# A change to a kernel

A Trainium2 kernel in raw Bass. Each change is traced through the code before it is run; then its result is given, and at the end why.

## The inputs

From the reference program:

~~~python
kernel_name = 'mk_seq_postln_d1_jaxref_r8_99b0c4'
~~~

The reference program's inputs, by name, type and shape:

~~~text
L0_attn_input_embeds: bfloat16 [8, 256, 128]
L0_attn_Wq: bfloat16 [1024, 128]
L0_attn_bq: bfloat16 [1024]
L0_attn_Wk: bfloat16 [1024, 128]
L0_attn_bk: bfloat16 [1024]
L0_attn_Wv: bfloat16 [1024, 128]
L0_attn_bv: bfloat16 [1024]
L0_attn_Wo: bfloat16 [128, 1024]
L0_attn_bo: bfloat16 [128]
L0_ffn_gate_w: float32 [128, 8]
L0_ffn_w1: float32 [8, 128, 64]
L0_ffn_b1: float32 [8, 64]
L0_ffn_w2: float32 [8, 64, 128]
L0_ffn_b2: float32 [8, 128]
~~~

## The kernel

This version passes the check below. Parts that the changes do not touch are left out, as marked.

~~~python
from contextlib import ExitStack
import concourse.bass as bass
import numpy as np
from concourse import mybir
ALU = mybir.AluOpType
ACT = mybir.ActivationFunctionType
BF16 = mybir.dt.bfloat16
F32 = mybir.dt.float32
U32 = mybir.dt.uint32
AX_X = mybir.AxisListType.X
P = 128
S = 256
HID = 128
NH = 16
DH = 64
NB = 8
TOK = NB * S
UH = 8
UNITS = NB * NH // UH
QT = S // P
EXPERTS = 8
EH = 64
NE = EXPERTS * EH // P
TC = 512
TT = TC // P
TILES = TOK // P
ROPE_BASE = 10000.0
EPS = 1e-5
M_ROW = 64
ROPE_DMAS = 8
def postln_block(nc, x, xT, wq, wk, wv, wo, bq, bk, bv, bo, gate_w, w1, b1, w2, b2,
                 cos, sin, ident, expert_of, expert_id, out):
    with ExitStack() as ctx:
        def sb(name, shape, dt):
            return ctx.enter_context(nc.sbuf_tensor(name, shape, dt))
        def sem(name):
            return ctx.enter_context(nc.semaphore(name))
        xT_sb = sb("xT_sb", [HID, TOK], BF16)
        x_sb = sb("x_sb", [P, TILES, HID], BF16)
        wqk_sb = sb("wqk_sb", [HID, 2, 8, P], BF16)
        wv_sb = sb("wv_sb", [HID, NH * DH], BF16)
        wo_sb = sb("wo_sb", [P, 8, HID], BF16)
        bqk_sb = sb("bqk_sb", [P, 2, 8], BF16)
# ... lines 44 to 49 left out
        cos_sb = sb("cos_sb", [P, S], BF16)
        sin_sb = sb("sin_sb", [P, S], BF16)
        id_sb = sb("id_sb", [P, P], BF16)
        raw = sb("raw", [P, 2, 2, 2, 2, S], BF16)
        by_cos = sb("by_cos", [P, 2, 2, 2, 2, S], BF16)
        by_sin = sb("by_sin", [P, 2, 2, 2, 2, S], BF16)
# ... lines 56 to 64 left out
        oT_sb = sb("oT_sb", [P, QT, 8, P], BF16)
        attn = sb("attn", [P, QT, HID], BF16)
        res = sb("res", [P, QT, HID], BF16)
        cen = sb("cen", [P, QT, HID], BF16)
# ... lines 69 to 73 left out
        rs1 = sb("rs1", [P, QT], F32)
        half_b = sb("half_b", [P, QT], BF16)
        mhalf = sb("mhalf", [P, TT], F32)
        x1 = sb("x1", [P, TILES, HID], BF16)
        x1T = sb("x1T", [HID, TOK], BF16)
# ... lines 79 to 117 left out
        def bank(name):
            return ctx.enter_context(nc.psum_tensor(name, [P, 512], F32))
        ps_s = [bank(f"ps_s{i}") for i in range(2)]
        ps_t = [bank(f"ps_t{i}") for i in range(2)]
        ps_o = [bank(f"ps_o{i}") for i in range(2)]
        ps_m = [bank(f"ps_m{i}") for i in range(2)]
        in_x = sem("in_x")
        in_rest = sem("in_rest")
# ... lines 126 to 131 left out
        pad_zero = sem("pad_zero")
        split_step = sem("split_step")
        proj_ready = sem("proj_ready")
        raw_ready = sem("raw_ready")
        sin_ready = sem("sin_ready")
        cos_ready = sem("cos_ready")
        rope_ready = sem("rope_ready")
        qk_in = [sem(f"qk_in{i}") for i in range(4)]
        m_in = [sem(f"m_in{i}") for i in range(2)]
        v_proj = sem("v_proj")
        v_ready = sem("v_ready")
        s_ready = sem("s_ready")
        max_done = sem("max_done")
# ... lines 145 to 152 left out
        norm_done = sem("norm_done")
        oT_psum = sem("oT_psum")
        oT_ready = sem("oT_ready")
        wo_done = sem("wo_done")
        ln_step = sem("ln_step")
        sd_ready = sem("sd_ready")
        x1T_psum = sem("x1T_psum")
        x1T_ready = sem("x1T_ready")
        logits_ready = sem("logits_ready")
        g_step = sem("g_step")
# ... lines 163 to 168 left out
        hs_ready = sem("hs_ready")
        y_ready = sem("y_ready")
        z_step = sem("z_step")
        rs2_ready = sem("rs2_ready")
        y_out = sem("y_out")
        stored = [sem(f"stored{i}") for i in range(2)]
        LN_STEPS = 12
        G_STEPS = 16
        Z_STEPS = 4
        block = ctx.enter_context(nc.Block())
        def need(eng, s, value):
            if isinstance(value, int) and value <= 0:
                return
            eng.wait_ge(s, value)
        def run(eng, slot):
            for T in range(-3, 1):
                slot(T, 0)
            with eng.Fori(0, 3) as it:
                for T in range(1, 5):
                    slot(T, it)
            for T in range(13, 17):
                slot(T, 0)
        def n(it, per_unit, units, more=0):
            return it * (4 * per_unit) + (per_unit * units + more)
        def has(T):
            return dict(attend=0 <= T < UNITS, maxima=0 <= T + 1 < UNITS, value=0 <= T + 2 < UNITS,
                        project=0 <= T + 3 < UNITS, close=T >= 2 and T % 2 == 0)
        @block.sync
        def _(sp):
            sp.dma_start(xT_sb[:, 0:TC], xT[:, 0:TC]).then_inc(in_x, 16)
            sp.dma_start(wqk_sb[:, 0], wq).then_inc(in_x, 16)
            sp.dma_start(wqk_sb[:, 1], wk).then_inc(in_x, 16)
            sp.dma_start(bqk_sb[:, 0], bq).then_inc(in_x, 16)
            sp.dma_start(bqk_sb[:, 1], bk).then_inc(in_x, 16)
            sp.dma_start(cos_sb[:], cos).then_inc(in_x, 16)
            sp.dma_start(sin_sb[:], sin).then_inc(in_x, 16)
            sp.dma_start(xT_sb[:, TC:TOK], xT[:, TC:TOK]).then_inc(in_rest, 16)
            sp.dma_start(wv_sb[:], wv).then_inc(in_rest, 16)
            sp.dma_start(wo_sb[:], wo).then_inc(in_rest, 16)
            sp.dma_start(bv_sb[:], bv).then_inc(in_rest, 16)
            sp.dma_start(bo_sb[:], bo).then_inc(in_rest, 16)
            sp.dma_start(id_sb[:], ident).then_inc(in_rest, 16)
            sp.dma_start(x_sb[:], x).then_inc(in_rest, 16)
            def slot(T, it):
                s = has(T)
                if s["maxima"]:
                    u = T + 1
                    need(sp, mT_ready, n(it, 1, u, 1))
                    if T in (-1, 0):
                        sp.wait_ge(pad_ready, 1 if T == -1 else 4)
                    dst = qk[M_ROW:M_ROW + 2, u % 4, 0, :, :]
                    sp.dma_start(dst, mT_sb[:, u % 2, :]).then_inc(m_in[u % 2], 16)
                if s["project"]:
                    u = T + 3
                    need(sp, rope_ready, n(it, 2, u, 2))
                    for g in range(4):
                        for half in range(2):
                            for_g = roped[32 * g:32 * g + 32, u % 2, half].rearrange("p a j s -> p (a j) s")
                            to = qk[32 * half:32 * half + 32, u % 4, :, :, :].rearrange(
                                "p a (j g) s -> p (a j) g s", g=4)[:, :, g, :]
                            sp.dma_start(to, for_g).then_inc(qk_in[u % 4], 16)
                if T == -3:
                    sp.dma_start(w1_sb[:], w1).then_inc(in_late, 16)
                    sp.dma_start(g_sb[:], gate_w).then_inc(in_late, 16)
                    for i in range(3):
                        sp.dma_start(b2_sb[8 * i:8 * i + 8, :], b2).then_inc(in_late, 16)
                    sp.dma_start(b1_sb[:], b1).then_inc(in_late, 16)
                    sp.dma_start(w2_sb[:], w2).then_inc(in_late, 16)
                    sp.dma_start(exp_of[:], expert_of).then_inc(in_late, 16)
                    sp.dma_start(exp_id[:], expert_id).then_inc(in_late, 16)
            run(sp, slot)
            for tc in range(TOK // TC):
                sp.wait_ge(y_out, tc + 1)
                sp.dma_start(out[:, TT * tc:TT * tc + TT, :], y_sb[:, tc % 2]).then_inc(stored[tc % 2], 16)
            for i in range(2):
                sp.wait_ge(stored[i], 16 * (TOK // TC // 2))
        @block.tensor
        def _(pe):
            read_out = [None, None]
            def take(i, reader, value):
                if read_out[i] is not None:
                    pe.wait_ge(*read_out[i])
                read_out[i] = (reader, value)
            pe.wait_ge(in_x, 7 * 16)
            def project(u, g, a, it):
                take(a, raw_ready, n(it, 4, u, 2 * g + a + 1))
                tok = it * (2 * S) + (u // 2) * S
                for half in range(2):
                    chunk = 4 * (u % 2) + 2 * g + half
                    mm = nc.tensor.matmul(ps_m[a][:, half * S:half * S + S], wqk_sb[:, a, chunk, :],
                                          xT_sb[:, bass.ds(tok, S)], start=True, stop=True)
                mm.then_inc(proj_ready, 1)
            def value(u, c, it):
                take(c, v_ready, n(it, 2, u, c + 1))
                tok = it * (2 * S) + (u // 2) * S + (u % 2) * P
                nc.tensor.matmul(ps_m[c][:], xT_sb[:, bass.ds(tok, P)], wv_sb[:, c * 512:c * 512 + 512],
                                 start=True, stop=True).then_inc(v_proj, 1)
            def maxima(u, h, it):
                if h == 0:
                    need(pe, qk_in[u % 4], it * (16 * ROPE_DMAS) + 16 * ROPE_DMAS * (u // 4 + 1))
                need(pe, max_done, n(it, UH, u, h - 1))
                for t in range(QT):
                    mm = nc.tensor.matmul(ps_s[h % 2][:, t * S:t * S + S],
                                          qk[0:DH, u % 4, 0, h, t * P:t * P + P],
                                          qk[0:DH, u % 4, 1, h, :], start=True, stop=True)
                mm.then_inc(s_ready, 1)
            def turn_maxima(u, it):
                take(0, mT_ready, n(it, 1, u, 1))
                pe.wait_ge(parts_ready, n(it, 1, u, 1))
                nc.tensor.transpose(ps_m[0][0:32, 0:P // 2].bitcast(BF16),
                                    m_parts[:, u % 2].rearrange("p a h t -> p (a h t)"),
                                    id_sb[:]).then_inc(mT_psum, 1)
            def scores(u, h, it):
                if h == 0:
                    need(pe, m_in[u % 2], it * 32 + 16 * (u // 2 + 1))
                need(pe, exp_done, n(it, UH, u, h - 1))
                for c in range(QT):
                    mm = nc.tensor.matmul(ps_t[h % 2][:, c * S:c * S + S],
                                          qk[:, u % 4, 1, h, c * P:c * P + P],
                                          qk[:, u % 4, 0, h, :], start=True, stop=True)
                mm.then_inc(t_ready, 1)
            def times_v(u, h, it):
                pe.wait_ge(exp_done, n(it, UH, u, h + 1))
                if h == 0:
                    pe.wait_ge(v_ready, n(it, 2, 2 * (u // 2), 4))
                if h % 2 == 0:
                    need(pe, norm_done, n(it, 4, u, h // 2 - 1))
                head = UH * (u % 2) + h
                for t in range(QT):
                    for c in range(QT):
                        col = (DH + 1) * (2 * (h % 2) + t)
                        mm = nc.tensor.matmul(ps_o[(h // 2) % 2][:, col:col + DH + 1],
                                              probs[:, h % 4, c, t * P:t * P + P],
                                              v_sb[:, (u // 2) % 2, c, head, :],
                                              start=(c == 0), stop=(c == QT - 1))
                mm.then_inc(pv_done, 1)
            def turn_o(b, t, it):
                take(t, oT_ready, it * 4 + 2 * b + t + 1)
                pe.wait_ge(norm_done, n(it, 4, 2 * b, 8))
                for c in range(8):
                    mm = nc.tensor.transpose(ps_m[t][:, 64 * c:64 * c + 64].bitcast(BF16),
                                             o_sb[:, b % 2, t, 2 * c:2 * c + 2, :].rearrange("p h d -> p (h d)"),
                                             id_sb[:])
                mm.then_inc(oT_psum, 1)
            def out_proj(b, it):
                take(0, ln_step, it * (2 * LN_STEPS) + LN_STEPS * b + 1)
                pe.wait_ge(oT_ready, it * 4 + 2 * b + 2)
                for t in range(QT):
                    for c in range(8):
                        mm = nc.tensor.matmul(ps_m[0][:, t * HID:t * HID + HID], oT_sb[:, t, c, :],
                                              wo_sb[:, c, :], start=(c == 0), stop=(c == 7))
                mm.then_inc(wo_done, 1)
            def turn_x1(b, it):
                take(1, x1T_ready, it * 2 + b + 2)
                pe.wait_ge(ln_step, it * (2 * LN_STEPS) + LN_STEPS * b + 11)
                for t in range(QT):
                    mm = nc.tensor.transpose(ps_m[1][:, 64 * t:64 * t + 64].bitcast(BF16),
                                             cen[:, t, :], id_sb[:])
                mm.then_inc(x1T_psum, 1)
            def slot(T, it):
                s = has(T)
                if T == -2:
                    pe.wait_ge(in_rest, 7 * 16)
                if T == -1:
                    pe.wait_ge(bv_ready, 1)
                    take(0, out_bias_ready, 1)
                    for c in range(8):
                        nc.tensor.matmul(ps_m[0][:, 0:HID], bv_rep[:, c, :], wo_sb[:, c, :],
                                         start=(c == 0), stop=False)
                    nc.tensor.matmul(ps_m[0][:, 0:HID], ones_row[:], bo_sb[:],
                                     start=False, stop=True).then_inc(bias_ready, 1)
                for i in range(UH):
                    if s["maxima"] and i < 4:
                        maxima(T + 1, 2 * i, it)
                    if s["attend"]:
                        scores(T, i, it)
                    if s["maxima"] and i < 4:
                        maxima(T + 1, 2 * i + 1, it)
                    if i < 2 and 0 <= T - 1:
                        times_v(T - 1, UH - 2 + i, it)
                    if i >= 2 and s["attend"]:
                        times_v(T, i - 2, it)
                    if s["project"] and 1 <= i <= 4:
                        project(T + 3, (i - 1) // 2, (i - 1) % 2, it)
                    if s["close"]:
                        b = (T - 2) // 2
                        if i in (2, 3):
                            turn_o(b, i - 2, it)
                        if i == 4:
                            out_proj(b, it)
                    if s["maxima"] and i == 5:
                        turn_maxima(T + 1, it)
                    if s["value"] and i >= 6:
                        value(T + 2, i - 6, it)
                if s["close"]:
                    turn_x1((T - 2) // 2, it)
            for T in range(-3, 1):
                slot(T, 0)
            with pe.Fori(0, 3) as it:
                pe.wait_ge(x1T_ready, it * 2 + 1)
                read_out[:] = [(v_ready, n(it, 2, 2, 1)), (v_ready, n(it, 2, 2, 2))]
                for T in range(1, 5):
                    slot(T, it)
            read_out[:] = [(v_ready, 2 * 14 + 1), (x1T_ready, 7)]
            for T in range(13, 17):
                slot(T, 0)
            take(0, g_step, 2)
            pe.wait_ge(x1T_ready, NB + 1)
            pe.wait_ge(split_step, 15)
            pe.wait_ge(in_late, 9 * 16)
            for t in range(TILES):
                for part in range(3):
                    mm = nc.tensor.matmul(ps_m[0][:, t * EXPERTS:(t + 1) * EXPERTS], x1T[:, t * P:t * P + P],
                                          g_p[:, part, :], start=(part == 0), stop=(part == 2))
            mm.then_inc(logits_ready, 1)
            def hidden(k):
                tc, c = k // NE, k % NE
                need(pe, gelu_done, k - 1)
                for part in range(3):
                    mm = nc.tensor.matmul(ps_t[k % 2][:], w1_p[:, part, c * P:c * P + P],
                                          x1T[:, tc * TC:tc * TC + TC], start=(part == 0), stop=(part == 2))
                mm.then_inc(h_ready, 1)
            def spread_weights(k):
                tc, c = k // NE, k % NE
                need(pe, hs_ready, k - 1)
                nc.tensor.matmul(ps_s[k % 2][:], exp_of[:, c, :], wtT[:, tc * TC:tc * TC + TC],
                                 start=True, stop=True).then_inc(w_ready, 1)
            def experts_out(tc, t):
                if t == 0:
                    pe.wait_ge(hs_ready, NE * (tc + 1))
                    need(pe, z_step, Z_STEPS * (tc - 2) + 1)
                y = ps_o[tc % 2][:, t * HID:t * HID + HID]
# ... lines 401 to 410 left out
            for i in range(2):
                take(i, wtT_ready, i + 1)
                pe.wait_ge(g_step, G_STEPS)
                for t in range(TILES // 2):
                    mm = nc.tensor.transpose(ps_m[i][0:24, 64 * t:64 * t + 64].bitcast(BF16),
                                             wt_p[:, 8 * i + t].rearrange("p a e -> p (a e)"), id_sb[:])
                mm.then_inc(wtT_psum, 1)
            pe.wait_ge(wtT_ready, 2)
            for k in range(NE * TOK // TC):
                if k >= 2:
# ... lines 421 to 427 left out
        def _(act):
            act.wait_ge(consts_ready, 1)
            def read_proj(u, g, a, it):
                act.wait_ge(proj_ready, n(it, 4, u, 2 * g + a + 1))
                if g == 0 and a == 0:
                    need(act, rope_ready, n(it, 2, u - 2, 2))
                for half in range(2):
                    chunk = 4 * (u % 2) + 2 * g + half
                    last = nc.scalar.activation(raw[:, u % 2, g, a, half, :], ps_m[a][:, half * S:half * S + S],
                                                ACT.Identity, bias=bqk[:, a, chunk:chunk + 1])
                last.then_inc(raw_ready, 1)
            def read_value(u, c, it):
                act.wait_ge(v_proj, n(it, 2, u, c + 1))
                nc.scalar.copy(v_sb[:, (u // 2) % 2, u % 2, UH * c:UH * c + UH, 0:DH],
                               ps_m[c][:].rearrange("p (h d) -> p h d", d=DH)).then_inc(v_ready, 1)
            def exp(u, h, it):
                act.wait_ge(t_ready, n(it, UH, u, h + 1))
                need(act, pv_done, n(it, UH, u, h - 3))
                nc.scalar.activation(probs[:, h % 4].rearrange("p c s -> p (c s)"), ps_t[h % 2][:], ACT.Exp,
                                     scale=DH ** -0.5).then_inc(exp_done, 1)
            def slot(T, it):
                s = has(T)
                for i in range(UH):
                    if s["attend"]:
                        exp(T, i, it)
                    if s["project"] and 1 <= i <= 4:
                        read_proj(T + 3, (i - 1) // 2, (i - 1) % 2, it)
                    if s["value"] and i >= 6:
                        read_value(T + 2, i - 6, it)
            run(act, slot)
            act.wait_ge(g_step, 2)
            nc.scalar.activation(g_e[:], g_sh[:], ACT.Exp).then_inc(g_exp, 1)
            act.wait_ge(in_late, 9 * 16)
            for k in range(NE * TOK // TC):
                act.wait_ge(h_ready, k + 1)
                need(act, hs_ready, k - 2)
                nc.scalar.activation(hg[:, k % 3, :], ps_t[k % 2][:], ACT.Gelu,
                                     bias=b1_sb[:, k % NE:k % NE + 1]).then_inc(gelu_done, 1)
        @block.gpsimd
        def _(pool):
            def times_sin(u, g, it):
                pool.wait_ge(raw_ready, n(it, 4, u, 2 * g + 2))
                need(pool, rope_ready, n(it, 2, u - 2, g + 1))
                nc.gpsimd.tensor_tensor(
                    by_sin[:, u % 2, g].rearrange("p a h s -> p (a h) s"),
                    raw[:, u % 2, g].rearrange("p a h s -> p (a h) s"),
                    sin_sb[:].unsqueeze(1).broadcast_to([P, 4, S]), ALU.mult).then_inc(sin_ready, 1)
            splits = [0]
            def step(ins):
                splits[0] += 1
                ins.then_inc(split_step, 1)
                pool.wait_ge(split_step, splits[0])
            def split(whole, rest, parts):
                step(nc.gpsimd.tensor_copy(parts(0), whole))
                step(nc.gpsimd.tensor_tensor(rest, whole, parts(0), ALU.subtract))
                step(nc.gpsimd.tensor_copy(parts(1), rest))
                step(nc.gpsimd.tensor_tensor(rest, rest, parts(1), ALU.subtract))
                step(nc.gpsimd.tensor_copy(parts(2), rest))
            def slot(T, it):
                s = has(T)
                if s["close"]:
                    b = (T - 2) // 2
                    def sqrt_var():
                        pool.wait_ge(ln_step, it * (2 * LN_STEPS) + LN_STEPS * b + 9)
                        nc.gpsimd.tensor_tensor(sd1[:], ve1[:], half_b[:], ALU.pow).then_inc(sd_ready, 1)
                if s["project"]:
                    times_sin(T + 3, 0, it)
                    times_sin(T + 3, 1, it)
                if s["close"]:
                    sqrt_var()
                if T == -1:
                    pool.wait_ge(in_late, 9 * 16)
                    split(w1_sb[:], w1_r[:], lambda i: w1_p[:, i, :])
                    split(g_sb[:], g_r[:], lambda i: g_p[:, i, :])
                    split(b2_sb[:], b2_r[:], lambda i: b2_p[:, i, :])
            pool.wait_ge(consts_ready, 1)
            run(pool, slot)
            for tc in range(TOK // TC):
                pool.wait_ge(z_step, Z_STEPS * (tc + 1))
                nc.gpsimd.tensor_tensor(rs2[:], ve2[:], mhalf[:], ALU.pow).then_inc(rs2_ready, 1)
        @block.vector
        def _(dve):
            dve.wait_ge(in_x, 7 * 16)
            nc.vector.tensor_copy(bqk[:], bqk_sb[:])
            nc.vector.memset(half_b[:], 0.5).then_inc(x1T_ready, 1)
            nc.vector.memset(mhalf[:], -0.5)
            nc.vector.memset(ones_row[:], 1.0)
            nc.vector.memset(v_sb[:].rearrange("p b c h d -> p (b c h) d")[:, :, DH:DH + 1], 1.0).then_inc(consts_ready, 1)
            dve.wait_ge(in_rest, 7 * 16)
            nc.vector.tensor_copy(bv_rep[:], bv_sb[:].unsqueeze(2).broadcast_to([P, 8, P])).then_inc(bv_ready, 1)
            def pad(i):
                nc.vector.memset(qk[M_ROW:P, i].rearrange("p a h s -> p (a h s)").bitcast(U32), 0).then_inc(pad_zero, 1)
                dve.wait_ge(pad_zero, i + 1)
                nc.vector.memset(qk[M_ROW:M_ROW + 2, i, 1], 1.0).then_inc(pad_ready, 1)
            def times_cos(u, g, it):
                dve.wait_ge(raw_ready, n(it, 4, u, 2 * g + 2))
                nc.vector.tensor_tensor(
                    by_cos[:, u % 2, g].rearrange("p a h s -> p (a h) s"),
                    raw[:, u % 2, g].rearrange("p a h s -> p (a h) s"),
                    cos_sb[:].unsqueeze(1).broadcast_to([P, 4, S]), ALU.mult).then_inc(cos_ready, 1)
            def rope(u, g, it):
                dve.wait_ge(cos_ready, n(it, 2, u, g + 1))
                dve.wait_ge(sin_ready, n(it, 2, u, g + 1))
                if g == 0:
                    w = 16 * ROPE_DMAS * ((u - 2) // 4 + 1)
                    need(dve, qk_in[(u - 2) % 4], it * (16 * ROPE_DMAS) + w)
                r, c, s = roped[:, u % 2, :, :, g, :], by_cos[:, u % 2, g], by_sin[:, u % 2, g]
                nc.vector.tensor_tensor(r[:, 0], c[:, :, 0, :], s[:, :, 1, :], ALU.subtract)
                nc.vector.tensor_tensor(r[:, 1], c[:, :, 1, :], s[:, :, 0, :], ALU.add).then_inc(rope_ready, 1)
            def row_maxima(u, h, it):
                dve.wait_ge(s_ready, n(it, UH, u, h + 1))
                nc.vector.tensor_reduce(row_max[:, u % 2, h, :], ps_s[h % 2][:].rearrange("p (t s) -> p t s", s=S),
                                        AX_X, ALU.max, negate=True).then_inc(max_done, 1)
            def max_parts(u, it):
                dve.wait_ge(max_done, n(it, UH, u, UH))
                need(dve, mT_psum, n(it, 1, u - 2, 1))
                nc.vector.tensor_copy(m_parts[:, u % 2, 0], row_max[:, u % 2]).then_inc(hi_ready, 1)
                dve.wait_ge(hi_ready, n(it, 1, u, 1))
                nc.vector.tensor_tensor(m_parts[:, u % 2, 1], row_max[:, u % 2], m_parts[:, u % 2, 0],
                                        ALU.subtract).then_inc(parts_ready, 1)
            def read_mT(u, it):
                dve.wait_ge(mT_psum, n(it, 1, u, 1))
                w = 16 * ((u - 2) // 2 + 1)
                need(dve, m_in[u % 2], it * 32 + w)
                nc.vector.tensor_copy(mT_sb[:, u % 2, :], ps_m[0][0:32, 0:P // 2].bitcast(BF16)).then_inc(mT_ready, 1)
            def normalise(u, pair, it):
                dve.wait_ge(pv_done, n(it, UH, u, 2 * pair + 2))
                o = ps_o[pair % 2][:, 0:4 * (DH + 1)].rearrange("p (k d) -> p k d", d=DH + 1)
                nc.vector.reciprocal(r_sum[:, pair % 2, :], o[:, :, DH]).then_inc(sum_inv, 1)
                dve.wait_ge(sum_inv, n(it, 4, u, pair + 1))
                b = u // 2
                head = UH * (u % 2) + 2 * pair
                nc.vector.tensor_tensor(
                    o_sb[:, b % 2, :, head:head + 2, :].rearrange("p t h d -> p h t d"),
                    o[:, :, 0:DH].rearrange("p (h t) d -> p h t d", t=QT),
                    r_sum[:, pair % 2, :].rearrange("p (h t) -> p h t", t=QT).unsqueeze(3).broadcast_to([P, 2, QT, DH]),
                    ALU.mult).then_inc(norm_done, 1)
            def read_oT(b, t, it):
                dve.wait_ge(oT_psum, it * 4 + 2 * b + t + 1)
                nc.vector.tensor_copy(oT_sb[:, t].rearrange("p c s -> p (c s)"),
                                      ps_m[t][:].bitcast(BF16)).then_inc(oT_ready, 1)
            def ln_one(b, it, part):
                base = LN_STEPS * b
                def to(k):
                    dve.wait_ge(ln_step, it * (2 * LN_STEPS) + base + k)
                if part == 0:
                    dve.wait_ge(wo_done, it * 2 + b + 1)
                    nc.vector.tensor_tensor(attn[:], ps_m[0][:, 0:QT * HID].rearrange("p (t d) -> p t d", d=HID),
                                            out_bias[:].unsqueeze(1).broadcast_to([P, QT, HID]),
                                            ALU.add).then_inc(ln_step, 1)
                elif part == 1:
                    to(1)
                    nc.vector.tensor_tensor(res[:], attn[:], x_sb[:, bass.ds(it * 4 + QT * b, QT), :],
                                            ALU.add).then_inc(ln_step, 1)
                    to(2)
                    nc.vector.bn_stats(st1[:, 0, :], res[:, 0, :]).then_inc(ln_step, 1)
                    to(3)
                    nc.vector.bn_stats(st1[:, 1, :], res[:, 1, :]).then_inc(ln_step, 1)
                    nc.vector.bn_aggr(mv1[:, 0, :], st1[:, 0, :]).then_inc(ln_step, 1)
                    to(5)
                    nc.vector.tensor_copy(mv1b[:, 0, :], mv1[:, 0, :]).then_inc(ln_step, 1)
                    nc.vector.bn_aggr(mv1[:, 1, :], st1[:, 1, :]).then_inc(ln_step, 1)
                    to(7)
                    nc.vector.tensor_copy(mv1b[:, 1, :], mv1[:, 1, :]).then_inc(ln_step, 1)
                    to(8)
                    nc.vector.tensor_scalar(ve1[:], mv1b[:, :, 1], EPS, None, ALU.add).then_inc(ln_step, 1)
                else:
                    for t in range(QT):
                        last = nc.vector.tensor_scalar(attn[:, t, :], res[:, t, :], mv1b[:, t, 0:1], None, ALU.subtract)
                    dve.wait_ge(sd_ready, it * 2 + b + 1)
                    nc.vector.reciprocal(rs1[:], sd1[:]).then_inc(ln_step, 1)
                    to(10)
                    for t in range(QT):
                        last = nc.vector.tensor_scalar(cen[:, t, :], attn[:, t, :], rs1[:, t:t + 1], None, ALU.mult)
                    last.then_inc(ln_step, 1)
                    to(11)
                    nc.vector.tensor_copy(x1[:, bass.ds(it * 4 + QT * b, QT), :], cen[:]).then_inc(ln_step, 1)
            def read_x1T(b, it):
                dve.wait_ge(x1T_psum, it * 2 + b + 1)
                nc.vector.tensor_copy(x1T[:, bass.ds(it * (2 * S) + b * S, S)],
                                      ps_m[1][:, 0:P].bitcast(BF16)).then_inc(x1T_ready, 1)
            def slot(T, it):
                s = has(T)
                b = (T - 2) // 2
                if T == -1:
                    dve.wait_ge(bias_ready, 1)
                    nc.vector.tensor_copy(out_bias[:], ps_m[0][:, 0:HID]).then_inc(out_bias_ready, 1)
                    dve.wait_ge(out_bias_ready, 1)
                for i in range(UH):
                    if s["maxima"] and i < 4:
                        row_maxima(T + 1, 2 * i, it)
                        row_maxima(T + 1, 2 * i + 1, it)
                    if s["close"] and i in (3, 4):
                        read_oT(b, i - 3, it)
                    if s["maxima"] and i == 4:
                        max_parts(T + 1, it)
                    if i == 1 and T - 1 >= 0:
                        normalise(T - 1, 3, it)
                    if s["attend"] and i in (3, 5, 7):
                        normalise(T, (i - 3) // 2, it)
                    if s["project"] and i in (3, 5):
                        times_cos(T + 3, (i - 3) // 2, it)
                    if s["close"] and i == 5:
                        ln_one(b, it, 0)
                    if s["maxima"] and i == 5:
                        read_mT(T + 1, it)
                    if s["close"] and i == 5:
                        ln_one(b, it, 1)
                    if s["project"] and i in (6, 7):
                        rope(T + 3, i - 6, it)
                if T == -3:
                    pad(0)
                if T == -2:
                    for i in range(1, 4):
                        pad(i)
                if s["close"]:
                    ln_one(b, it, 2)
                    read_x1T(b, it)
            run(dve, slot)
            link = [0]
            def gate(ins):
                link[0] += 1
                ins.then_inc(g_step, 1)
                dve.wait_ge(g_step, link[0])
            def over_experts(a):
                return a.unsqueeze(2).broadcast_to([P, TILES, EXPERTS])
            dve.wait_ge(logits_ready, 1)
            logits = ps_m[0][:, 0:TILES * EXPERTS].rearrange("p (t e) -> p t e", e=EXPERTS)
            gate(nc.vector.tensor_reduce(g_mx[:], logits, AX_X, ALU.max))
            gate(nc.vector.tensor_tensor(g_sh[:], logits, over_experts(g_mx[:]), ALU.subtract))
            dve.wait_ge(g_exp, 1)
            gate(nc.vector.tensor_reduce(g_sum[:], g_e[:], AX_X, ALU.add))
            gate(nc.vector.reciprocal(g_rs[:], g_sum[:]))
            gate(nc.vector.tensor_tensor(gates[:], g_e[:], over_experts(g_rs[:]), ALU.mult))
            for t in range(TILES):
                last = nc.vector.max(out=top_v[:, t, :], in_=gates[:, t, :])
# ... lines 664 to 681 left out
            for i in range(2):
                dve.wait_ge(wtT_psum, i + 1)
                nc.vector.tensor_copy(wtT[:, i * 1024:i * 1024 + 1024],
                                      ps_m[i][0:24, :].bitcast(BF16)).then_inc(wtT_ready, 1)
            def weigh(k):
                tc, c = k // NE, k % NE
                dve.wait_ge(w_ready, k + 1)
                dve.wait_ge(gelu_done, k + 1)
                need(dve, y_ready, tc - 1)
                nc.vector.tensor_tensor(hs[:, tc % 2, c, :], hg[:, k % 3, :], ps_s[k % 2][:],
                                        ALU.mult).then_inc(hs_ready, 1)
            def ln_two(tc):
                base = Z_STEPS * tc
                dve.wait_ge(y_ready, tc + 1)
                y = ps_o[tc % 2][:].rearrange("p (t d) -> p t d", d=HID)
                nc.vector.tensor_tensor(z[:, tc % 2], y, x1[:, TT * tc:TT * tc + TT, :], ALU.add).then_inc(z_step, 1)
                dve.wait_ge(z_step, base + 1)
                for t in range(TT):
                    last = nc.vector.bn_stats(st2[:, t, :], z[:, tc % 2, t, :])
                last.then_inc(z_step, 1)
                dve.wait_ge(z_step, base + 2)
                for t in range(TT):
                    last = nc.vector.bn_aggr(mv2[:, t, :], st2[:, t, :])
                last.then_inc(z_step, 1)
                dve.wait_ge(z_step, base + 3)
                nc.vector.tensor_scalar(ve2[:], mv2[:, :, 1], EPS, None, ALU.add).then_inc(z_step, 1)
                dve.wait_ge(rs2_ready, tc + 1)
                need(dve, stored[tc % 2], 16 * (tc // 2))
                for t in range(TT):
                    last = nc.vector.tensor_scalar(y_sb[:, tc % 2, t, :], z[:, tc % 2, t, :], mv2[:, t, 0:1],
                                                   rs2[:, t:t + 1], ALU.subtract, ALU.mult)
                last.then_inc(y_out, 1)
            for k in range(NE * TOK // TC):
                weigh(k)
# ... lines 716 to 719 left out
def kernel(L0_attn_input_embeds, L0_attn_Wq, L0_attn_bq, L0_attn_Wk, L0_attn_bk, L0_attn_Wv, L0_attn_bv,
# ... lines 721 to 726 left out
    def by_half(w):
        w = np.asarray(w)
        w = w.reshape(4, 4, 2, 32, -1).transpose(4, 0, 2, 1, 3)
        return np.ascontiguousarray(w.reshape(w.shape[0], 8, P))
    inv_freq = (1.0 / ROPE_BASE ** (np.arange(0, DH, 2, dtype=np.float32) / np.float32(DH))).astype(np.float32)
    angle = np.arange(S, dtype=np.float32)[None, :] * np.tile(inv_freq, 4)[:, None]
# ... lines 733 to 737 left out
    arrays = {
# ... lines 739 to 757 left out
        "expert_id": np.tile(np.arange(EXPERTS, dtype=np.float32), (P, 1)),
    }
    nc = bacc.Bacc("TRN2", target_bir_lowering=False, num_devices=1)
    args = {k: nc.dram_tensor(f"in_{k}", v.shape, mybir.dt.from_np(v.dtype), kind="ExternalInput").ap()
            for k, v in arrays.items()}
    out = nc.dram_tensor("out", (P, TILES, HID), F32, kind="ExternalOutput").ap()
# ... lines 764 to 768 left out
~~~

## The check

Each version is built for the chip and then run in the instruction-level simulator with its race detector on. The run must end, and the outputs must be finite and agree with the reference within bounds. A version can fail by a data race, a semaphore race, a deadlock, NaN or inf, wrong values, a read of memory that it has not written, or a refusal by the build. The simulator fills memory that was never written with NaN and refuses most reads of bytes that still belong to an earlier tile.

## Change 1, to the kernel above

~~~diff
--- before.py
+++ after.py
@@ -26,6 +26,8 @@
 TILES = TOK // P
 ROPE_BASE = 10000.0
 EPS = 1e-5
+EARLY = 3
+PROJECT_AT = (0, 0, 1, 1)
 M_ROW = 64
 ROPE_DMAS = 8
 def postln_block(nc, x, xT, wq, wk, wv, wo, bq, bk, bv, bo, gate_w, w1, b1, w2, b2,
@@ -135,6 +137,7 @@
         raw_ready = sem("raw_ready")
         sin_ready = sem("sin_ready")
         cos_ready = sem("cos_ready")
+        cos1_ready = sem("cos1_ready")
         rope_ready = sem("rope_ready")
         qk_in = [sem(f"qk_in{i}") for i in range(4)]
         m_in = [sem(f"m_in{i}") for i in range(2)]
@@ -172,9 +175,14 @@
         rs2_ready = sem("rs2_ready")
         y_out = sem("y_out")
         stored = [sem(f"stored{i}") for i in range(2)]
-        LN_STEPS = 12
+        LN_STEPS = 11
         G_STEPS = 16
         Z_STEPS = 4
+        def maxima_at(T, i):
+            u, h = (T + 1, EARLY + i) if i < UH - EARLY else (T + 2, i - (UH - EARLY))
+            return [(u, h)] if 0 <= u < UNITS else []
+        def steps_of(at, i):
+            return [k for k, j in enumerate(at) if j == i]
         block = ctx.enter_context(nc.Block())
         def need(eng, s, value):
             if isinstance(value, int) and value <= 0:
@@ -191,7 +199,7 @@
         def n(it, per_unit, units, more=0):
             return it * (4 * per_unit) + (per_unit * units + more)
         def has(T):
-            return dict(attend=0 <= T < UNITS, maxima=0 <= T + 1 < UNITS, value=0 <= T + 2 < UNITS,
+            return dict(attend=0 <= T < UNITS, maxima=0 <= T + 1 < UNITS, early=0 <= T + 2 < UNITS, value=0 <= T + 2 < UNITS,
                         project=0 <= T + 3 < UNITS, close=T >= 2 and T % 2 == 0)
         @block.sync
         def _(sp):
@@ -318,12 +326,12 @@
                         mm = nc.tensor.matmul(ps_m[0][:, t * HID:t * HID + HID], oT_sb[:, t, c, :],
                                               wo_sb[:, c, :], start=(c == 0), stop=(c == 7))
                 mm.then_inc(wo_done, 1)
-            def turn_x1(b, it):
-                take(1, x1T_ready, it * 2 + b + 2)
-                pe.wait_ge(ln_step, it * (2 * LN_STEPS) + LN_STEPS * b + 11)
+            def turn_x1(b):
+                take(1, x1T_ready, b + 1)
+                pe.wait_ge(ln_step, LN_STEPS * (b + 1))
                 for t in range(QT):
                     mm = nc.tensor.transpose(ps_m[1][:, 64 * t:64 * t + 64].bitcast(BF16),
-                                             cen[:, t, :], id_sb[:])
+                                             x1[:, QT * b + t, :], id_sb[:])
                 mm.then_inc(x1T_psum, 1)
             def slot(T, it):
                 s = has(T)
@@ -338,42 +346,41 @@
                     nc.tensor.matmul(ps_m[0][:, 0:HID], ones_row[:], bo_sb[:],
                                      start=False, stop=True).then_inc(bias_ready, 1)
                 for i in range(UH):
-                    if s["maxima"] and i < 4:
-                        maxima(T + 1, 2 * i, it)
+                    for u, h in maxima_at(T, i):
+                        maxima(u, h, it)
                     if s["attend"]:
                         scores(T, i, it)
-                    if s["maxima"] and i < 4:
-                        maxima(T + 1, 2 * i + 1, it)
                     if i < 2 and 0 <= T - 1:
                         times_v(T - 1, UH - 2 + i, it)
                     if i >= 2 and s["attend"]:
                         times_v(T, i - 2, it)
-                    if s["project"] and 1 <= i <= 4:
-                        project(T + 3, (i - 1) // 2, (i - 1) % 2, it)
+                    if s["project"]:
+                        for k in steps_of(PROJECT_AT, i):
+                            project(T + 3, k // 2, k % 2, it)
                     if s["close"]:
                         b = (T - 2) // 2
                         if i in (2, 3):
                             turn_o(b, i - 2, it)
-                        if i == 4:
+                        if i == 5:
                             out_proj(b, it)
                     if s["maxima"] and i == 5:
                         turn_maxima(T + 1, it)
                     if s["value"] and i >= 6:
                         value(T + 2, i - 6, it)
-                if s["close"]:
-                    turn_x1((T - 2) // 2, it)
+                if T >= 13:
+                    turn_x1(2 * (T - 13))
+                    turn_x1(2 * (T - 13) + 1)
             for T in range(-3, 1):
                 slot(T, 0)
             with pe.Fori(0, 3) as it:
-                pe.wait_ge(x1T_ready, it * 2 + 1)
                 read_out[:] = [(v_ready, n(it, 2, 2, 1)), (v_ready, n(it, 2, 2, 2))]
                 for T in range(1, 5):
                     slot(T, it)
-            read_out[:] = [(v_ready, 2 * 14 + 1), (x1T_ready, 7)]
+            read_out[:] = [(v_ready, 2 * 14 + 1), (v_ready, 2 * 14 + 2)]
             for T in range(13, 17):
                 slot(T, 0)
             take(0, g_step, 2)
-            pe.wait_ge(x1T_ready, NB + 1)
+            pe.wait_ge(x1T_ready, NB)
             pe.wait_ge(split_step, 15)
             pe.wait_ge(in_late, 9 * 16)
             for t in range(TILES):
@@ -440,6 +447,9 @@
                 act.wait_ge(v_proj, n(it, 2, u, c + 1))
                 nc.scalar.copy(v_sb[:, (u // 2) % 2, u % 2, UH * c:UH * c + UH, 0:DH],
                                ps_m[c][:].rearrange("p (h d) -> p h d", d=DH)).then_inc(v_ready, 1)
+            def read_oT(b, t, it):
+                act.wait_ge(oT_psum, it * 4 + 2 * b + t + 1)
+                nc.scalar.copy(oT_sb[:, t].rearrange("p c s -> p (c s)"), ps_m[t][:].bitcast(BF16)).then_inc(oT_ready, 1)
             def exp(u, h, it):
                 act.wait_ge(t_ready, n(it, UH, u, h + 1))
                 need(act, pv_done, n(it, UH, u, h - 3))
@@ -450,8 +460,11 @@
                 for i in range(UH):
                     if s["attend"]:
                         exp(T, i, it)
-                    if s["project"] and 1 <= i <= 4:
-                        read_proj(T + 3, (i - 1) // 2, (i - 1) % 2, it)
+                    if s["project"]:
+                        for k in steps_of(PROJECT_AT, i):
+                            read_proj(T + 3, k // 2, k % 2, it)
+                    if s["close"] and i in (3, 4):
+                        read_oT((T - 2) // 2, i - 3, it)
                     if s["value"] and i >= 6:
                         read_value(T + 2, i - 6, it)
             run(act, slot)
@@ -465,13 +478,13 @@
                                      bias=b1_sb[:, k % NE:k % NE + 1]).then_inc(gelu_done, 1)
         @block.gpsimd
         def _(pool):
-            def times_sin(u, g, it):
+            def times(u, g, it, by, table, done):
                 pool.wait_ge(raw_ready, n(it, 4, u, 2 * g + 2))
                 need(pool, rope_ready, n(it, 2, u - 2, g + 1))
                 nc.gpsimd.tensor_tensor(
-                    by_sin[:, u % 2, g].rearrange("p a h s -> p (a h) s"),
+                    by[:, u % 2, g].rearrange("p a h s -> p (a h) s"),
                     raw[:, u % 2, g].rearrange("p a h s -> p (a h) s"),
-                    sin_sb[:].unsqueeze(1).broadcast_to([P, 4, S]), ALU.mult).then_inc(sin_ready, 1)
+                    table[:].unsqueeze(1).broadcast_to([P, 4, S]), ALU.mult).then_inc(done, 1)
             splits = [0]
             def step(ins):
                 splits[0] += 1
@@ -491,8 +504,9 @@
                         pool.wait_ge(ln_step, it * (2 * LN_STEPS) + LN_STEPS * b + 9)
                         nc.gpsimd.tensor_tensor(sd1[:], ve1[:], half_b[:], ALU.pow).then_inc(sd_ready, 1)
                 if s["project"]:
-                    times_sin(T + 3, 0, it)
-                    times_sin(T + 3, 1, it)
+                    times(T + 3, 0, it, by_sin, sin_sb, sin_ready)
+                    times(T + 3, 0, it, by_cos, cos_sb, cos_ready)
+                    times(T + 3, 1, it, by_sin, sin_sb, sin_ready)
                 if s["close"]:
                     sqrt_var()
                 if T == -1:
@@ -509,7 +523,7 @@
         def _(dve):
             dve.wait_ge(in_x, 7 * 16)
             nc.vector.tensor_copy(bqk[:], bqk_sb[:])
-            nc.vector.memset(half_b[:], 0.5).then_inc(x1T_ready, 1)
+            nc.vector.memset(half_b[:], 0.5)
             nc.vector.memset(mhalf[:], -0.5)
             nc.vector.memset(ones_row[:], 1.0)
             nc.vector.memset(v_sb[:].rearrange("p b c h d -> p (b c h) d")[:, :, DH:DH + 1], 1.0).then_inc(consts_ready, 1)
@@ -519,14 +533,14 @@
                 nc.vector.memset(qk[M_ROW:P, i].rearrange("p a h s -> p (a h s)").bitcast(U32), 0).then_inc(pad_zero, 1)
                 dve.wait_ge(pad_zero, i + 1)
                 nc.vector.memset(qk[M_ROW:M_ROW + 2, i, 1], 1.0).then_inc(pad_ready, 1)
-            def times_cos(u, g, it):
-                dve.wait_ge(raw_ready, n(it, 4, u, 2 * g + 2))
+            def times_cos(u, it):
+                dve.wait_ge(raw_ready, n(it, 4, u, 4))
                 nc.vector.tensor_tensor(
-                    by_cos[:, u % 2, g].rearrange("p a h s -> p (a h) s"),
-                    raw[:, u % 2, g].rearrange("p a h s -> p (a h) s"),
-                    cos_sb[:].unsqueeze(1).broadcast_to([P, 4, S]), ALU.mult).then_inc(cos_ready, 1)
+                    by_cos[:, u % 2, 1].rearrange("p a h s -> p (a h) s"),
+                    raw[:, u % 2, 1].rearrange("p a h s -> p (a h) s"),
+                    cos_sb[:].unsqueeze(1).broadcast_to([P, 4, S]), ALU.mult).then_inc(cos1_ready, 1)
             def rope(u, g, it):
-                dve.wait_ge(cos_ready, n(it, 2, u, g + 1))
+                dve.wait_ge((cos_ready, cos1_ready)[g], n(it, 1, u, 1))
                 dve.wait_ge(sin_ready, n(it, 2, u, g + 1))
                 if g == 0:
                     w = 16 * ROPE_DMAS * ((u - 2) // 4 + 1)
@@ -550,10 +564,12 @@
                 w = 16 * ((u - 2) // 2 + 1)
                 need(dve, m_in[u % 2], it * 32 + w)
                 nc.vector.tensor_copy(mT_sb[:, u % 2, :], ps_m[0][0:32, 0:P // 2].bitcast(BF16)).then_inc(mT_ready, 1)
-            def normalise(u, pair, it):
+            def invert_sums(u, pair, it):
                 dve.wait_ge(pv_done, n(it, UH, u, 2 * pair + 2))
                 o = ps_o[pair % 2][:, 0:4 * (DH + 1)].rearrange("p (k d) -> p k d", d=DH + 1)
                 nc.vector.reciprocal(r_sum[:, pair % 2, :], o[:, :, DH]).then_inc(sum_inv, 1)
+            def normalise(u, pair, it):
+                o = ps_o[pair % 2][:, 0:4 * (DH + 1)].rearrange("p (k d) -> p k d", d=DH + 1)
                 dve.wait_ge(sum_inv, n(it, 4, u, pair + 1))
                 b = u // 2
                 head = UH * (u % 2) + 2 * pair
@@ -562,10 +578,6 @@
                     o[:, :, 0:DH].rearrange("p (h t) d -> p h t d", t=QT),
                     r_sum[:, pair % 2, :].rearrange("p (h t) -> p h t", t=QT).unsqueeze(3).broadcast_to([P, 2, QT, DH]),
                     ALU.mult).then_inc(norm_done, 1)
-            def read_oT(b, t, it):
-                dve.wait_ge(oT_psum, it * 4 + 2 * b + t + 1)
-                nc.vector.tensor_copy(oT_sb[:, t].rearrange("p c s -> p (c s)"),
-                                      ps_m[t][:].bitcast(BF16)).then_inc(oT_ready, 1)
             def ln_one(b, it, part):
                 base = LN_STEPS * b
                 def to(k):
@@ -598,14 +610,12 @@
                     nc.vector.reciprocal(rs1[:], sd1[:]).then_inc(ln_step, 1)
                     to(10)
                     for t in range(QT):
-                        last = nc.vector.tensor_scalar(cen[:, t, :], attn[:, t, :], rs1[:, t:t + 1], None, ALU.mult)
+                        last = nc.vector.tensor_scalar(x1[:, bass.ds(it * 4 + QT * b + t, 1), :].rearrange("p o d -> p (o d)"),
+                                                       attn[:, t, :], rs1[:, t:t + 1], None, ALU.mult)
                     last.then_inc(ln_step, 1)
-                    to(11)
-                    nc.vector.tensor_copy(x1[:, bass.ds(it * 4 + QT * b, QT), :], cen[:]).then_inc(ln_step, 1)
-            def read_x1T(b, it):
-                dve.wait_ge(x1T_psum, it * 2 + b + 1)
-                nc.vector.tensor_copy(x1T[:, bass.ds(it * (2 * S) + b * S, S)],
-                                      ps_m[1][:, 0:P].bitcast(BF16)).then_inc(x1T_ready, 1)
+            def read_x1T(b):
+                dve.wait_ge(x1T_psum, b + 1)
+                nc.vector.tensor_copy(x1T[:, b * S:b * S + S], ps_m[1][:, 0:P].bitcast(BF16)).then_inc(x1T_ready, 1)
             def slot(T, it):
                 s = has(T)
                 b = (T - 2) // 2
@@ -614,35 +624,36 @@
                     nc.vector.tensor_copy(out_bias[:], ps_m[0][:, 0:HID]).then_inc(out_bias_ready, 1)
                     dve.wait_ge(out_bias_ready, 1)
                 for i in range(UH):
-                    if s["maxima"] and i < 4:
-                        row_maxima(T + 1, 2 * i, it)
-                        row_maxima(T + 1, 2 * i + 1, it)
-                    if s["close"] and i in (3, 4):
-                        read_oT(b, i - 3, it)
-                    if s["maxima"] and i == 4:
+                    done = ([(T - 1, 3)] if i == 1 and T >= 1 else
+                            [(T, (i - 3) // 2)] if i in (3, 5, 7) and s["attend"] else [])
+                    for u, pair in done:
+                        invert_sums(u, pair, it)
+                    for u, h in maxima_at(T, i):
+                        row_maxima(u, h, it)
+                    for u, pair in done:
+                        normalise(u, pair, it)
+                    if s["maxima"] and i == UH - EARLY - 1:
                         max_parts(T + 1, it)
-                    if i == 1 and T - 1 >= 0:
-                        normalise(T - 1, 3, it)
-                    if s["attend"] and i in (3, 5, 7):
-                        normalise(T, (i - 3) // 2, it)
-                    if s["project"] and i in (3, 5):
-                        times_cos(T + 3, (i - 3) // 2, it)
-                    if s["close"] and i == 5:
+                    if s["project"] and i == 2:
+                        times_cos(T + 3, it)
+                    if s["close"] and i == 6:
                         ln_one(b, it, 0)
-                    if s["maxima"] and i == 5:
+                    if s["maxima"] and i == UH - EARLY:
                         read_mT(T + 1, it)
-                    if s["close"] and i == 5:
+                    if s["project"] and i == 4:
+                        rope(T + 3, 0, it)
+                    if s["project"] and i == 6:
+                        rope(T + 3, 1, it)
+                    if s["close"] and i == 6:
                         ln_one(b, it, 1)
-                    if s["project"] and i in (6, 7):
-                        rope(T + 3, i - 6, it)
-                if T == -3:
-                    pad(0)
-                if T == -2:
-                    for i in range(1, 4):
+                if T in (-3, -2):
+                    for i in ((0,), (1, 2, 3))[T + 3]:
                         pad(i)
                 if s["close"]:
                     ln_one(b, it, 2)
-                    read_x1T(b, it)
+                if T >= 13:
+                    read_x1T(2 * (T - 13))
+                    read_x1T(2 * (T - 13) + 1)
             run(dve, slot)
             link = [0]
             def gate(ins):
~~~

### Trace

1. Hunks in the diff's order.
 - Constants: EARLY = 3, PROJECT_AT = (0,0,1,1).
 - New semaphore cos1_ready; LN_STEPS goes from 12 to 11; helpers maxima_at and steps_of are added; has gains early.
 - PE turn_x1: drops `it`, waits on 11*(b+1), transposes x1 instead of cen, and moves to T >= 13.
 - PE slot: maxima order comes from maxima_at, project moves to i = 0 and 1 (ps_m[0], ps_m[1]), out_proj moves to i = 5. Around Fori, the x1T_ready wait is removed and the read_out seeds change. The tail waits for x1T_ready NB.
 - ACT: gains read_oT (ps_m[t] to oT_sb) at i = 3, 4; read_proj moves to i = 0, 1.
 - Pool: times computes sin for both g and cos for g = 0.
 - DVE setup: the increment on x1T_ready goes. times_cos handles g = 1 only, rope waits per g, normalise is split, and read_oT is removed.
 - DVE ln_one writes x1 directly; read_x1T uses static indices.
 - DVE slot: new positions for row_maxima, rope (4, 6), ln_one parts 0 and 1 (6), read_x1T at T >= 13; max_parts (i = 4) and read_mT (i = 5) keep theirs.

2. Do the maxima streams agree? At T = -2, maxima_at gives nothing for i < 5 (u = -1), then (0,0), (0,1), (0,2). At T = -1, i = 0..4 gives (0,3)..(0,7) and i = 5..7 gives (1,0)..(1,2). PE and DVE use the same helper. maxima(1,0) needs max_done 8-1 = 7, so the reader of (0,6), the former user of ps_s[0], is finished. At T = 14, u = 16 is excluded. max_parts(T+1) at i = 4 follows row_maxima(T+1,7) and waits for max_done 8u+8. This closes.

3. Is qk ready for the early maxima? maxima(T+2,0) waits for the eight DMAs through `need(pe, qk_in[u % 4], ...)`. For u = 0 the value is 128, and the projection and rope were issued at T = -3. Overwriting qk slot (T+3)%4 waits for rope_ready 2u+2. DVE reaches that increment at i = 6, after normalise(T-1,3), which depends on pv_done of the last head of T-1. Those scores were finished.

4. RoPE buffers. Pool writes by_cos[:, u%2, 0] after `need(pool, rope_ready, n(it, 2, u - 2, g + 1))`. DVE writes by_cos[..., 1] itself, after waiting for raw_ready 4u+4, which ACT raises only behind its own wait for rope_ready 2(u-2)+2. For u = 0 cos_ready and cos1_ready each reach 1, matching n(it, 1, u, 1); u = 3 gives 4 for each. sin_ready still advances by 2. ACT overwrites raw only after rope_ready 2(u-2)+2, which implies that both products of u-2 were consumed. Both Pool operands lie in SBUF, and the cos product is the same kind of mult as the sin product that Pool already ran before the change, so the engine is legal here.

5. Projection at i = 0 and 1. At T = -1 the bias product takes bank 0, then project(2,0,0) waits for out_bias_ready 1. DVE supplies that at the beginning of its T = -1 slot, after its T = -2 work. PE has already issued everything that work needs. project g = 1 waits for raw_ready of g = 0, and ACT issues those reads at i = 0. No cycle appears here.

6. Fori seeds: value(2,c) is the last bank use at T = 0, with v_ready 5 and 6, equal to n(0,2,2,c+1). At it = 1 the seeds are 13 and 14, matching u = 6. After the loop u = 14 gives 29 and 30. These are right.

7. ACT read_oT: it reads PSUM and writes 2-byte SBUF, which ScalarE may do. Could it overwrite oT_sb while out_proj(b-1) reads it? It waits for oT_psum from turn_o(b), issued after out_proj(b-1). The Trainium skill's TensorE page states that MATMULs complete in program order, so the earlier reads are over.

8. Split normalise: at i = 3 invert_sums(T,0) waits for pv_done 8T+2, from times_v(T,1) at PE i = 3. The row_maxima between needs (T+1,6), issued by PE earlier in i = 3. The PSUM bank is protected from PE by norm_done. Nothing cyclic.

9. Bank ps_m[0] at a closing slot, T = 2, b = 0, it = 0, on PE:
 - i = 0, 1: project(5, ...) takes it.
 - i = 2: turn_o(0,0) leaves (oT_ready, 1).
 - i = 5: out_proj executes `take(0, ln_step, it * (2 * LN_STEPS) + LN_STEPS * b + 1)`, leaving read_out[0] = (ln_step, 1).
 - i = 5, next: turn_maxima(3) executes `take(0, mT_ready, ...)`, so PE waits for ln_step >= 1 before issuing the transpose that increments mT_psum to 4.
 Who raises ln_step from 0? Only ln_one does, and its first increment is in part 0, the attn add.

10. DVE in the same slot. At i = 4 come max_parts(3) and rope(5,0). At i = 5: invert, row_maxima(4,0), normalise(2,1), then `if s["maxima"] and i == UH - EARLY: read_mT(T + 1, it)`. 8 - 3 = 5, so read_mT(3) runs in this iteration and waits for mT_psum 4. `if s["close"] and i == 6: ln_one(b, it, 0)` belongs to the next iteration. In source text ln_one stands above read_mT, but the different i puts it after.

11. Can either wait be met otherwise? mT_psum stands at 3 after units 0, 1, 2, and its only increment is in turn_maxima. ln_step is 0, since no slot before T = 2 closes. PE waits for DVE's ln_one part 0; DVE waits for PE's turn_maxima. Both queues issue in order, so the cycle is certain on every schedule. In the original code ln_one part 0 came before read_mT within i = 5, which met this wait.

12. Does DVE really reach that point? row_maxima(4,0) needs PE's maxima(4,0), issued at the head of PE i = 5. normalise(2,1) needs pv_done through times_v(2,3), also issued at PE i = 5 before out_proj. out_proj itself needs both oT_ready increments, which ACT gives at i = 3, 4. So both engines arrive at their blocked waits.

13. Remaining places. turn_x1 at T = 13..16 covers b = 0..7 and waits for ln_step 11(b+1); ln_one now makes exactly 11 increments. T = 16 needs 88, and b = 7 closes there. x1T_ready reaches 8 = NB. x1 is written before each transpose through that wait. These would agree, but lie beyond T = 2.

14. Weighing: no race or unwritten read was found in slots T = -3 to 1. The first and certain fault is the PE/DVE cycle in slot T = 2 over ln_step and mT_psum. The forecast is that the run stops with engines waiting for each other.

Verdict before the run: it deadlocks (chance of passing: 3 in 100).

### Result

The version deadlocked.

~~~text
DeadlockException: Deadlock detected!
simulate(): machine quiescent with 6 timeline(s) still parked — deadlock:
  Core 0: DVE waits for PE, PE waits for DVE.
  The program has branches, so an instruction said to be still to come may never run.
  Core 0: DVE is stuck at I-2832 (EventSemaphore, just before kernel.py:566): mT_psum (Sem128) is 3 and must be >= 4. PE I-551 (Matmult, kernel.py:286) adds 1 on each pass of its loop, and PE is stuck in that loop at I-767; 5 more instructions would add to it.
  Core 0: PE is stuck at I-767 (RegisterAlu, just before kernel.py:286): ln_step (Sem138) is 0 and must be >= 1. DVE I-2843 (TensorTensor, kernel.py:587) would add 1, but comes 5 instructions after I-2832, where DVE is stuck; 43 more instructions would add to it.
  Core 0: PL is stuck at I-2469 (TensorTensor, kernel.py:505): ln_step (Sem138) is 0 and must be >= 9. DVE I-2843 (TensorTensor, kernel.py:587) would add 1, but comes 5 instructions after I-2832, where DVE is stuck; 43 more instructions would add to it.
  Core 0: SP is stuck at I-144 (DMACopy, kernel.py:228): mT_ready (Sem129) is 3 and must be >= 4. DVE I-2742 (TensorCopy, kernel.py:566) adds 1 on each pass of its loop, and DVE is stuck in that loop at I-2832; 5 more instructions would add to it.
  Core 0: ACT is stuck at I-2062 (EventSemaphore, just before kernel.py:456): t_ready (Sem130) is 22 and must be >= 23. PE I-413 (Matmult, kernel.py:294) adds 1 on each pass of its loop, and PE is stuck in that loop at I-767; 55 more instructions would add to it.
~~~

## Trying a fix

Steps 9 to 11 hold. DVE at mT_psum 3 of 4 is `read_mT(3)`; PE at ln_step 0 of 1 is `turn_maxima(3)` behind `out_proj(0)`. The repair puts `ln_one` part 0 back at i = 5, before `read_mT`; PE's order already suits that.

~~~diff
--- before.py
+++ after.py
@@ -637,5 +637,5 @@
                     if s["project"] and i == 2:
                         times_cos(T + 3, it)
-                    if s["close"] and i == 6:
+                    if s["close"] and i == 5:
                         ln_one(b, it, 0)
                     if s["maxima"] and i == UH - EARLY:
~~~

Part 0 now needs only wo_done, which PE gives at i = 5 after ACT's two oT_ready increments. Its ln_step increment frees `turn_maxima`, whose mT_psum frees `read_mT`. The 11 increments per block stay in order, and attn has no new reader in between. A later fault could still be hidden, in the loop's seeds or the x1T tail, but their counts 13, 14, 29, 30, 88 and 8 agree, so a pass is expected. Chance of passing: 88 in 100.

The patched version passed the check.

The pass confirms that the cycle is gone and that the counts reached after slot T = 2 hold; the patched version was not run on a chip. The patch cures the fault with no added wait. It gives up the move of `ln_one` part 0 to i = 6, so DVE again waits for wo_done at i = 5, ahead of `read_mT`; the rest of the change stays.

## Why change 1 failed

The rule comes from the code: each queue waits in its own order, so the read that frees a bank has to stand before the same queue's wait for that bank's next product. Before the change, DVE's i = 5 ran `ln_one(b, it, 0)` ahead of `read_mT`, which matched PE's order; the change moved it to i = 6, behind `read_mT`. A chip would hang too (not run); the Trainium skill's page on debugging hangs lists unsatisfiable semaphore waits as a cause.

The trace in hindsight. Steps 9 to 11 decided it and hold. ACT's count of 22 also fits PE stopping at i = 5 of T = 2, since 8 * 2 + 6 = 22.

The doubts closed in steps 2 to 8 up to that slot agree with a run that reached it. Step 13, on `turn_x1` and the eleven increments of ln_step, lies beyond the stop; the patched version keeps those lines and passes.

To carry over. When work is moved between slots on one engine, list for each shared PSUM bank the order in which the producer engine takes it and the order in which the consumer engines read it. Where a recorded reader and the wait for the bank's next product are in one queue, check that the reader stands first; where they are in different queues, check that no chain of waits leads from the reader back to that next product.
